# Small memsets on the Pool queue between the indirect gathers of the neighbour-sum stages

A Trainium2 kernel in raw Bass, reviewed for correctness before it was run.

## The reference

~~~python
import numpy as np
import jax
import jax.numpy as jnp
def _softmax(x, axis=-1):
    return jax.nn.softmax(x, axis=axis)
def _gelu(x):
    return jax.nn.gelu(x, approximate=True)
def _silu(x):
    return jax.nn.silu(x)
def _sigmoid(x):
    return jax.nn.sigmoid(x)
def _layernorm(x, axis=-1, eps=1e-05):
    m = jnp.mean(x, axis=axis, keepdims=True)
    v = jnp.var(x, axis=axis, keepdims=True)
    return (x - m) / jnp.sqrt(v + eps)
def _scatter_add(tgt, idx, src, axis=0):
    return tgt.at[idx].add(src)
def _segment_sum(src, seg, n):
    return jax.ops.segment_sum(src, seg, n)
kernel_name = 'mk_gnn_resnorm_d4_gnn_r8_01b8b1'
def setup_inputs(seed: int=0):
    np.random.seed(seed)
    _w = jnp.asarray
    def _rec_inputs():
        import jax
        import jax.numpy as jnp
        _gk = jax.random.key(seed)
        x = -0.0002117 + 1 * jax.random.normal(jax.random.fold_in(_gk, 1), (6250, 256), jnp.float32)
        src = jax.random.randint(jax.random.fold_in(_gk, 2), (100000,), 0, 6250, jnp.int32)
        dst = jax.random.randint(jax.random.fold_in(_gk, 3), (100000,), 0, 6250, jnp.int32)
        _o = jnp.argsort(dst, stable=True)
        src = src[_o]
        dst = dst[_o]
        edge_attr_256 = 5.93493e-05 + 1.00006 * jax.random.normal(jax.random.fold_in(_gk, 13), (100000, 256), jnp.float32)
        edge_weight = jax.random.uniform(jax.random.fold_in(_gk, 15), (100000,), jnp.float32, 0.0, 1)
        return (x, src, dst, edge_attr_256, edge_weight)
    x, src, dst, edge_attr_256, edge_weight = _rec_inputs()
    def _L0_gnn_setup():
        import jax, jax.numpy as jnp
        import numpy as np
        N = 12500
        E = 200000
        IN = 256
        HID = 256
        EPS = 1e-05
        def _bn(h, gamma, beta):
            mean = jnp.mean(h, axis=0)
            var = jnp.var(h, axis=0)
            return gamma * (h - mean) * jax.lax.rsqrt(var + EPS) + beta
        key = jax.random.key(seed)
        ks = jax.random.split(key, 12)
        s_in = 1.0 / np.sqrt(IN)
        s_hid = 1.0 / np.sqrt(HID)
        return {'x': jax.random.normal(ks[0], (N, IN), dtype=jnp.float32), 'edge_index': jax.random.randint(ks[1], (2, E), 0, N, dtype=jnp.int64), 'w1': jax.random.uniform(ks[2], (HID, IN), jnp.float32, -s_in, s_in), 'b1': jax.random.uniform(ks[3], (HID,), jnp.float32, -s_in, s_in), 'g1': jnp.ones((HID,), jnp.float32), 'beta1': jnp.zeros((HID,), jnp.float32), 'wr': jax.random.uniform(ks[4], (HID, HID), jnp.float32, -s_hid, s_hid), 'br': jax.random.uniform(ks[5], (HID,), jnp.float32, -s_hid, s_hid), 'wroot': jax.random.uniform(ks[6], (HID, HID), jnp.float32, -s_hid, s_hid), 'w2': jax.random.uniform(ks[7], (IN, HID), jnp.float32, -s_hid, s_hid), 'b2': jax.random.uniform(ks[8], (IN,), jnp.float32, -s_hid, s_hid), 'g2': jnp.ones((IN,), jnp.float32), 'beta2': jnp.zeros((IN,), jnp.float32)}
    _L0_gnn_all = _L0_gnn_setup()
    _L0_gnn_in = {k: v for k, v in _L0_gnn_all.items() if k in ('w1', 'b1', 'g1', 'beta1', 'wr', 'br', 'wroot', 'w2', 'b2', 'g2', 'beta2')}
    del _L0_gnn_all
    def _L1_gnn_setup():
        import jax, jax.numpy as jnp
        import numpy as np
        N_NODES = 12500
        N_EDGES = 400000
        D_IN = 256
        D_OUT = 256
        key = jax.random.key(seed)
        k1, k2, k3, k4, k5, k6 = jax.random.split(key, 6)
        x = jax.random.normal(k1, (N_NODES, D_IN), dtype=jnp.float32)
        edge_val = jax.random.uniform(k2, (N_EDGES,), dtype=jnp.float32)
        stdv = 1.0 / np.sqrt(D_OUT)
        W = jax.random.uniform(k3, (D_IN, D_OUT), dtype=jnp.float32, minval=-stdv, maxval=stdv)
        b = jax.random.uniform(k4, (D_OUT,), dtype=jnp.float32, minval=-stdv, maxval=stdv)
        edge_row = jax.random.randint(k5, (N_EDGES,), 0, N_NODES, dtype=jnp.int32)
        edge_col = jax.random.randint(k6, (N_EDGES,), 0, N_NODES, dtype=jnp.int32)
        return {'x': x, 'edge_val': edge_val, 'W': W, 'b': b, 'edge_row': edge_row, 'edge_col': edge_col}
    _L1_gnn_all = _L1_gnn_setup()
    _L1_gnn_in = {k: v for k, v in _L1_gnn_all.items() if k in ('W', 'b')}
    del _L1_gnn_all
    def _L2_gnn_setup():
        import jax, jax.numpy as jnp
        import numpy as np
        N, E = (6250, 100000)
        IN_C, HID_C, OUT_C = (256, 256, 256)
        def _gcn_prep(edge_index, n_nodes):
            src = jnp.concatenate([edge_index[0], jnp.arange(n_nodes, dtype=edge_index.dtype)])
            dst = jnp.concatenate([edge_index[1], jnp.arange(n_nodes, dtype=edge_index.dtype)])
            deg = jax.ops.segment_sum(jnp.ones_like(dst, dtype=jnp.float32), dst, num_segments=n_nodes)
            deg_inv_sqrt = jnp.where(deg > 0, jax.lax.rsqrt(jnp.maximum(deg, 1.0)), 0.0)
            norm = deg_inv_sqrt[src] * deg_inv_sqrt[dst]
            return (src, dst, norm)
        def _gcn_layer(x, src, dst, norm, W, b, n_nodes):
            h = x @ W
            msg = h[src] * norm[:, None]
            out = jax.ops.segment_sum(msg, dst, num_segments=n_nodes)
            return out + b
        key = jax.random.key(seed)
        ks = jax.random.split(key, 8)
        x_piece = jax.random.normal(ks[0], (N, IN_C), dtype=jnp.float32)
        edge_index_piece = jax.random.randint(ks[1], (2, E), 0, N, dtype=jnp.int64)
        batch = jnp.zeros((N,), dtype=jnp.int64)
        def glorot(k, fan_in, fan_out):
            s = jnp.sqrt(6.0 / (fan_in + fan_out)).astype(jnp.float32)
            return jax.random.uniform(k, (fan_in, fan_out), jnp.float32, -s, s)
        return {'x_piece': x_piece, 'edge_index_piece': edge_index_piece, 'batch': batch, 'W1': glorot(ks[2], IN_C, HID_C), 'b1': jnp.zeros((HID_C,), jnp.float32), 'W2': glorot(ks[3], HID_C, HID_C), 'b2': jnp.zeros((HID_C,), jnp.float32), 'W3': glorot(ks[4], HID_C, OUT_C), 'b3': jnp.zeros((OUT_C,), jnp.float32)}
    _L2_gnn_all = _L2_gnn_setup()
    _L2_gnn_in = {k: v for k, v in _L2_gnn_all.items() if k in ('W1', 'b1', 'W2', 'b2', 'W3', 'b3')}
    del _L2_gnn_all
    def _L3_gnn_setup():
        import jax, jax.numpy as jnp
        import numpy as np
        N, E, D = (6250, 37500, 256)
        BN_EPS = 1e-05
        def _bn(z, gamma, beta, mean, var):
            return (z - mean) * jax.lax.rsqrt(var + BN_EPS) * gamma + beta
        key = jax.random.key(seed)
        ks = jax.random.split(key, 8)
        s = 1.0 / np.sqrt(D)
        return {'x': jax.random.normal(ks[0], (N, D), dtype=jnp.float32), 'edge_index': jax.random.randint(ks[1], (2, E), 0, N, dtype=jnp.int64), 'edge_attr': jax.random.normal(ks[2], (E, D), dtype=jnp.float32), 'W1': jax.random.normal(ks[3], (D, D), dtype=jnp.float32) * s, 'b1': jnp.zeros((D,), jnp.float32), 'W2': jax.random.normal(ks[4], (D, D), dtype=jnp.float32) * s, 'b2': jnp.zeros((D,), jnp.float32), 'bn1_gamma': jnp.ones((D,), jnp.float32), 'bn1_beta': jnp.zeros((D,), jnp.float32), 'bn1_mean': jnp.zeros((D,), jnp.float32), 'bn1_var': jnp.ones((D,), jnp.float32), 'bn2_gamma': jnp.ones((D,), jnp.float32), 'bn2_beta': jnp.zeros((D,), jnp.float32), 'bn2_mean': jnp.zeros((D,), jnp.float32), 'bn2_var': jnp.ones((D,), jnp.float32)}
    _L3_gnn_all = _L3_gnn_setup()
    _L3_gnn_in = {k: v for k, v in _L3_gnn_all.items() if k in ('W1', 'b1', 'W2', 'b2', 'bn1_gamma', 'bn1_beta', 'bn1_mean', 'bn1_var', 'bn2_gamma', 'bn2_beta', 'bn2_mean', 'bn2_var')}
    del _L3_gnn_all
    return {'x': x, 'src': src, 'dst': dst, 'edge_attr_256': edge_attr_256, 'edge_weight': edge_weight, 'L0_gnn_w1': _L0_gnn_in['w1'], 'L0_gnn_b1': _L0_gnn_in['b1'], 'L0_gnn_g1': _L0_gnn_in['g1'], 'L0_gnn_beta1': _L0_gnn_in['beta1'], 'L0_gnn_wr': _L0_gnn_in['wr'], 'L0_gnn_br': _L0_gnn_in['br'], 'L0_gnn_wroot': _L0_gnn_in['wroot'], 'L0_gnn_w2': _L0_gnn_in['w2'], 'L0_gnn_b2': _L0_gnn_in['b2'], 'L0_gnn_g2': _L0_gnn_in['g2'], 'L0_gnn_beta2': _L0_gnn_in['beta2'], 'L1_gnn_W': _L1_gnn_in['W'], 'L1_gnn_b': _L1_gnn_in['b'], 'L2_gnn_W1': _L2_gnn_in['W1'], 'L2_gnn_b1': _L2_gnn_in['b1'], 'L2_gnn_W2': _L2_gnn_in['W2'], 'L2_gnn_b2': _L2_gnn_in['b2'], 'L2_gnn_W3': _L2_gnn_in['W3'], 'L2_gnn_b3': _L2_gnn_in['b3'], 'L3_gnn_W1': _L3_gnn_in['W1'], 'L3_gnn_b1': _L3_gnn_in['b1'], 'L3_gnn_W2': _L3_gnn_in['W2'], 'L3_gnn_b2': _L3_gnn_in['b2'], 'L3_gnn_bn1_gamma': _L3_gnn_in['bn1_gamma'], 'L3_gnn_bn1_beta': _L3_gnn_in['bn1_beta'], 'L3_gnn_bn1_mean': _L3_gnn_in['bn1_mean'], 'L3_gnn_bn1_var': _L3_gnn_in['bn1_var'], 'L3_gnn_bn2_gamma': _L3_gnn_in['bn2_gamma'], 'L3_gnn_bn2_beta': _L3_gnn_in['bn2_beta'], 'L3_gnn_bn2_mean': _L3_gnn_in['bn2_mean'], 'L3_gnn_bn2_var': _L3_gnn_in['bn2_var']}
def reference(x, src, dst, edge_attr_256, edge_weight, L0_gnn_w1, L0_gnn_b1, L0_gnn_g1, L0_gnn_beta1, L0_gnn_wr, L0_gnn_br, L0_gnn_wroot, L0_gnn_w2, L0_gnn_b2, L0_gnn_g2, L0_gnn_beta2, L1_gnn_W, L1_gnn_b, L2_gnn_W1, L2_gnn_b1, L2_gnn_W2, L2_gnn_b2, L2_gnn_W3, L2_gnn_b3, L3_gnn_W1, L3_gnn_b1, L3_gnn_W2, L3_gnn_b2, L3_gnn_bn1_gamma, L3_gnn_bn1_beta, L3_gnn_bn1_mean, L3_gnn_bn1_var, L3_gnn_bn2_gamma, L3_gnn_bn2_beta, L3_gnn_bn2_mean, L3_gnn_bn2_var):
    import jax
    import jax.numpy as jnp
    def _L0_gnn_ref(x, edge_index, w1, b1, g1, beta1, wr, br, wroot, w2, b2, g2, beta2):
        import jax, jax.numpy as jnp
        import numpy as np
        N = 12500
        E = 200000
        IN = 256
        HID = 256
        EPS = 1e-05
        def _bn(h, gamma, beta):
            mean = jnp.mean(h, axis=0)
            var = jnp.var(h, axis=0)
            return gamma * (h - mean) * jax.lax.rsqrt(var + EPS) + beta
        n = x.shape[0]
        h = _bn(x @ w1.T + b1, g1, beta1)
        src, dst = (edge_index[0], edge_index[1])
        agg = jax.ops.segment_sum(h[src], dst, num_segments=n)
        conv = agg @ wr.T + br + h @ wroot.T
        h = jax.nn.gelu(conv, approximate=False)
        out = _bn(h @ w2.T + b2, g2, beta2) + x
        return out
    def _L1_gnn_ref(x, edge_val, W, b, edge_row, edge_col):
        import jax, jax.numpy as jnp
        import numpy as np
        N_NODES = 12500
        N_EDGES = 400000
        D_IN = 256
        D_OUT = 256
        support = jnp.matmul(x, W)
        gathered = support[edge_col] * edge_val[:, None]
        out = jax.ops.segment_sum(gathered, edge_row, num_segments=x.shape[0])
        return out + b
    def _L2_gnn_ref(x_piece, edge_index_piece, batch, W1, b1, W2, b2, W3, b3):
        import jax, jax.numpy as jnp
        import numpy as np
        N, E = (6250, 100000)
        IN_C, HID_C, OUT_C = (256, 256, 256)
        def _gcn_prep(edge_index, n_nodes):
            src = jnp.concatenate([edge_index[0], jnp.arange(n_nodes, dtype=edge_index.dtype)])
            dst = jnp.concatenate([edge_index[1], jnp.arange(n_nodes, dtype=edge_index.dtype)])
            deg = jax.ops.segment_sum(jnp.ones_like(dst, dtype=jnp.float32), dst, num_segments=n_nodes)
            deg_inv_sqrt = jnp.where(deg > 0, jax.lax.rsqrt(jnp.maximum(deg, 1.0)), 0.0)
            norm = deg_inv_sqrt[src] * deg_inv_sqrt[dst]
            return (src, dst, norm)
        def _gcn_layer(x, src, dst, norm, W, b, n_nodes):
            h = x @ W
            msg = h[src] * norm[:, None]
            out = jax.ops.segment_sum(msg, dst, num_segments=n_nodes)
            return out + b
        n_nodes = x_piece.shape[0]
        src, dst, norm = _gcn_prep(edge_index_piece, n_nodes)
        x = _gcn_layer(x_piece, src, dst, norm, W1, b1, n_nodes)
        x = jax.nn.gelu(x)
        x = _gcn_layer(x, src, dst, norm, W2, b2, n_nodes)
        x = jax.nn.gelu(x)
        x = _gcn_layer(x, src, dst, norm, W3, b3, n_nodes)
        return x
    def _L3_gnn_ref(x, edge_index, edge_attr, W1, b1, W2, b2, bn1_gamma, bn1_beta, bn1_mean, bn1_var, bn2_gamma, bn2_beta, bn2_mean, bn2_var):
        import jax, jax.numpy as jnp
        import numpy as np
        N, E, D = (6250, 37500, 256)
        BN_EPS = 1e-05
        def _bn(z, gamma, beta, mean, var):
            return (z - mean) * jax.lax.rsqrt(var + BN_EPS) * gamma + beta
        src, dst = (edge_index[0], edge_index[1])
        msg = jax.nn.relu(x[src] + edge_attr)
        agg = jax.ops.segment_sum(msg, dst, num_segments=x.shape[0])
        conv_out = x + agg
        h = x + conv_out
        f = _bn(h, bn1_gamma, bn1_beta, bn1_mean, bn1_var)
        f = jax.nn.gelu(f @ W1.T + b1, approximate=False)
        f = f @ W2.T + b2
        return _bn(h + f, bn2_gamma, bn2_beta, bn2_mean, bn2_var)
    edge_index = jnp.stack([src, dst])
    batch0 = jnp.zeros((6250,), jnp.int32)
    x = _layernorm(x + _L0_gnn_ref(x, edge_index, L0_gnn_w1, L0_gnn_b1, L0_gnn_g1, L0_gnn_beta1, L0_gnn_wr, L0_gnn_br, L0_gnn_wroot, L0_gnn_w2, L0_gnn_b2, L0_gnn_g2, L0_gnn_beta2), axis=-1)
    x = _layernorm(x + _L1_gnn_ref(x, edge_weight, L1_gnn_W, L1_gnn_b, src, dst), axis=-1)
    x = _layernorm(x + _L2_gnn_ref(x, edge_index, batch0, L2_gnn_W1, L2_gnn_b1, L2_gnn_W2, L2_gnn_b2, L2_gnn_W3, L2_gnn_b3), axis=-1)
    x = _layernorm(x + _L3_gnn_ref(x, edge_index, edge_attr_256, L3_gnn_W1, L3_gnn_b1, L3_gnn_W2, L3_gnn_b2, L3_gnn_bn1_gamma, L3_gnn_bn1_beta, L3_gnn_bn1_mean, L3_gnn_bn1_var, L3_gnn_bn2_gamma, L3_gnn_bn2_beta, L3_gnn_bn2_mean, L3_gnn_bn2_var), axis=-1)
    return x
_drawn_inputs = setup_inputs
def setup_inputs(seed=0):
    import zlib
    import numpy as np
    out = dict(_drawn_inputs(seed))
    spreads = {'L0_gnn_g1': (1.0, 0.2),
     'L0_gnn_beta1': (0.0, 0.1),
     'L0_gnn_g2': (1.0, 0.2),
     'L0_gnn_beta2': (0.0, 0.1),
     'L2_gnn_b1': (0.0, 0.1),
     'L2_gnn_b2': (0.0, 0.1),
     'L2_gnn_b3': (0.0, 0.1),
     'L3_gnn_b1': (0.0, 0.8),
     'L3_gnn_b2': (0.0, 0.676),
     'L3_gnn_bn1_gamma': (1.0, 0.2),
     'L3_gnn_bn1_beta': (0.0, 0.8),
     'L3_gnn_bn1_mean': (0.0, 0.8),
     'L3_gnn_bn1_var': (1.0, 0.2),
     'L3_gnn_bn2_gamma': (1.0, 0.2),
     'L3_gnn_bn2_beta': (0.0, 0.785),
     'L3_gnn_bn2_mean': (0.0, 0.702),
     'L3_gnn_bn2_var': (1.0, 0.2)}
    factors = {'L0_gnn_b1': 8.0, 'L0_gnn_br': 8.0, 'L0_gnn_b2': 8.0}
    for name, (base, spread) in spreads.items():
        noise = np.random.default_rng([zlib.crc32(name.encode()), seed]).standard_normal(out[name].shape)
        drawn = base * np.exp(spread * noise) if base else spread * noise
        out[name] = jnp.asarray(drawn.astype(out[name].dtype))
    for name, factor in factors.items():
        out[name] = (out[name] * factor).astype(out[name].dtype)
    return out
~~~

## The kernel before

This version passed the check below.

Parts that the change does not touch are left out, as marked.

~~~python
from contextlib import ExitStack
import concourse.bass as bass
from concourse import mybir
P = 128
ALU = mybir.AluOpType
ACT = mybir.ActivationFunctionType
ET = mybir.EngineType
F32 = mybir.dt.float32
I32 = mybir.dt.int32
U16 = mybir.dt.uint16
EPS = 1e-5
ds = bass.ds
BATCH = 4
SLOTS = 64
GROUPS = SLOTS // BATCH
ONEHOTS = 8
EAS = 8
BEHIND = 4
BANKS = 4
WORDS = 8
REC_U = 4
def gnn_kernel(nc, a, out):
    N, D = a["x"].shape
    E = a["src"].shape[0]
    T = -(-N // P)
    LAST = N - (T - 1) * P
    NP = T * P
    DH = D // P
    W = D + 1
    B = -(-E // P)
    KT = -(-B // P)
    KLAST = B - (KT - 1) * P
    NAT = KT * P
    PAIRS = -(-(B + T) // (2 * BATCH)) * (2 * BATCH)
    HALF = PAIRS // 2
    QB = PAIRS // BATCH
    GB = -(-B // BATCH)
    TT = T + 1
    PAD = T * P
    assert DH == 2 and HALF <= 512 and PAD > N and SLOTS >= T + 3 + 2 * BATCH
    assert WORDS == 2 * BATCH and SLOTS * W < 1 << 16 and B < 1 << 16 and SLOTS & (SLOTS - 1) == BANKS & (BANKS - 1) == 0
    sums = [nc.dram_tensor(f"sums_by_src{j}", (NP + P, D), F32).ap() for j in range(BATCH)]
    rec_u_dram = nc.dram_tensor("records_put_in_order", (KT * P * P, REC_U), I32).ap()
    table = {k: nc.dram_tensor(f"table_{k}", (NP, D), F32).ap() for k in ("g0", "g1", "g2", "x3")}
    table["x"] = a["x"]
    with ExitStack() as ctx:
        def sb(name, shape, dt=F32):
            return ctx.enter_context(nc.sbuf_tensor(name, shape, dt))
        sems = {}
        def sm(name):
            if name not in sems:
                sems[name] = ctx.enter_context(nc.semaphore(name))
            return sems[name]
        acc4 = ctx.enter_context(nc.psum_tensor("acc4", [P, BANKS * 512], F32))
        high = [ctx.enter_context(nc.psum_tensor(f"bank{i}", [P, 512], F32)) for i in range(BANKS, 8)]
        bank = [acc4[:, i * 512:(i + 1) * 512] for i in range(BANKS)] + [h[:, :] for h in high]
        X = sb("X", [P, T * D])
        H = sb("H", [P, T * D])
        ring = sb("ring", [P, SLOTS * W])
        ring_v = ring[:, :].rearrange("p (s w) -> p s w", w=W)
        idx = {"dst": sb("idx_dst", [P, B], I32)}
        dl = {"dst": sb("dl_dst", [P, PAIRS])}
        prow = {"dst": sb("prow_dst", [1, QB * WORDS], U16)}
        lasts = {"dst": sb("lasts_dst", [1, QB * 2], U16)}
        need = {"dst": sb("need_dst", [1, 2 * P], U16)}
        need_cols = sb("need_cols", [P, 4])
        tile_end = {"dst": sb("tile_end_dst", [1, TT], I32)}
        onehot = sb("onehot", [P, ONEHOTS, P])
        wt = {k: sb(f"wt_{k}", [P, DH, D]) for k in "abcd"}
        iota_row = sb("iota_row", [P, P])
        ident = sb("ident", [P, P])
        below = sb("below", [P, P])
        upto = sb("upto", [P, P])
        ones = sb("ones", [P, P])
        bias = sb("bias", [P, 3, D])
        stats = sb("stats", [P, DH, T * 6])
        ln_stats = stats[:, 0, :]
        pcol = sb("pcol", [P, 7, DH])
        kcol = sb("kcol", [P, KT])
        ln_w = sb("ln_w", [P, 3, T])
        mean = sb("mean", [P, T])
        std = sb("std", [P, T])
        rstd = sb("rstd", [P, T])
        deg = sb("deg", [P, T])
        dis = sb("dis", [P, T])
        bn_mv = sb("bn_mv", [P, DH, 2])
        bn_s = sb("bn_s", [P, 5, DH])
        unsorted = sb("unsorted", [1, 1], I32)
        dcol = sb("dcol", [P, 1])
        cols = {"dst": sb("cols_dst", [P, 6])}
        cols_i = sb("cols_i", [P, 2], I32)
        E1 = sb("E1", [P, max(3 * PAIRS + PAIRS // 2, EAS * D + B)])
        src_q, w_q = E1[:, 0:PAIRS], E1[:, PAIRS:2 * PAIRS]
        to_q = E1[:, 2 * PAIRS:3 * PAIRS].bitcast(I32)
        y_at = E1[0:1, 3 * PAIRS:3 * PAIRS + PAIRS // 2].bitcast(U16)
        EA = E1[:, 0:EAS * D].rearrange("p (s d) -> p s d", d=D)
        wnat3 = E1[:, 6 * D:10 * D].rearrange("p (q h d) -> p q h d", q=2, h=DH)
        eid = E1[:, EAS * D:EAS * D + B].bitcast(I32)
        idx_ap = {"dst": idx["dst"][:, :]}
        dl_ap = {"dst": dl["dst"][:, :]}
        def nat(i, dt=F32):
            part = H[:, i * NAT:(i + 1) * NAT]
            return part if dt == F32 else part.bitcast(dt)
        dstf, srcf, w_n = (nat(i) for i in range(3))
        src_i, dst_i, next_i = (nat(i, I32) for i in range(3, 6))
        key, mask, scan, slot_f = (nat(i) for i in range(6, 10))
        first, same = dstf, nat(3)
        node_tile, node_lane = (H[:, 11 * NAT + 512 + i * NAT:11 * NAT + 512 + (i + 1) * NAT] for i in range(2))
        nextf = scan
        cnt = H[:, 11 * NAT:11 * NAT + 64]
        cnt_d = H[:, 11 * NAT + 64:11 * NAT + 128]
        base = H[:, 11 * NAT + 128:11 * NAT + 192]
        bc = {"dst": H[:, 11 * NAT + 256:11 * NAT + 512]}
        mask_i = mask.bitcast(I32)
        sel = H[:, 4 * NAT:4 * NAT + KT * PAIRS].rearrange("p (j c) -> p j c", j=KT)
        scr = {"dst": {"b": X[:, 0:PAIRS], "oh": X[:, PAIRS:2 * PAIRS], "t": X[:, 2 * PAIRS:3 * PAIRS], "sel": sel}}
        assert KT * PAIRS <= 7 * NAT and 13 * NAT + 512 <= T * D
        pre = [X[:, (3 + KT) * PAIRS + i * NAT:(3 + KT) * PAIRS + (i + 1) * NAT] for i in range(3)]
        assert (3 + KT) * PAIRS + 3 * NAT <= T * D
        stage_rec = ring[:, 0:16 * REC_U].bitcast(I32).rearrange("p (s w) -> p s w", w=REC_U)
        stage_rec_f = ring[:, 0:16 * REC_U].rearrange("p (s w) -> p s w", w=REC_U)
        stage_idx = ring[:, 16 * REC_U:16 * REC_U + 16].bitcast(I32)
        XR = ring[:, 0:T * D]
        wnat = ring[:, T * D:T * D + 4 * DH * D].rearrange("p (q h d) -> p q h d", q=4, h=DH)
        TMP0 = T * D + 4 * DH * D
        NTMP = (SLOTS * W - TMP0) // D
        assert NTMP >= 6
        def tmp(i):
            return ring[:, TMP0 + i * D:TMP0 + (i + 1) * D]
        aT0 = [tmp(0), tmp(1)]
        dg = [tmp(2)[:, 0:P], tmp(2)[:, P:2 * P]]
        c_bc = [tmp(3)[:, 0:P], tmp(3)[:, P:2 * P], tmp(4)[:, 0:P], tmp(4)[:, P:2 * P]]
        zero = tmp(6)
        assert NTMP >= 7
        diag, eqw, cT = (ring[:, i * 2 * BATCH * P:(i + 1) * 2 * BATCH * P].rearrange("p (s j) -> p s j", j=P) for i in range(3))
        rows_at = 3 * 2 * BATCH * P
        rows = ring[:, rows_at:rows_at + 4 * BATCH * D].rearrange("p (s d) -> p s d", d=D)
        GT = 4
        part = ring[:, 0:2 * BATCH * GT * D].rearrange("p (h j c) -> p h j c", j=BATCH, c=GT * D)
        assert 2 * BATCH * GT * D <= T * D
        assert rows_at + 4 * BATCH * D <= T * D
        def buf4(i):
            return [ring[:, (4 * i + j) * D:(4 * i + j + 1) * D] for j in range(4)]
        aT, gA, gB, hT, mT = (buf4(i) for i in range(5))
        Z = ring[:, 20 * D:20 * D + 8 * D]
        block = ctx.enter_context(nc.Block())
        def tile(buf, t):
            return buf[:, t * D:(t + 1) * D]
        def chunk(buf, h):
            return buf[:, h * P:(h + 1) * P]
        AGGS = [("dst", "x"), ("src", "y"), ("dst", "g0"), ("dst", "g1"), ("dst", "g2"), ("dst", "x3")]
        def landing(n, k):
            n -= n > 1
            size = lambda kk: min(BATCH, B - kk * BATCH)
            g = k % GROUPS
            each = sum(size(kk) for kk in range(g, GB, GROUPS))
            return sm(f"gathered{g}"), 16 * (n * each + sum(size(kk) for kk in range(g, k + 1, GROUPS)))
        def before_stage(n):
            return n - (n > 1)
        def written(name):
            return sm(f"written_{name}"), 16 * T
        @block.sync
        def _(sp):
            def load(dst, src, sem):
                sp.dma_start(dst, src).then_inc(sem, 16)
            def by_blocks(dst, src, skip, sem):
                v = dst.rearrange("p (j e) -> p j e", j=KT)
                full = (KT - 1) * P * P
                load(v[:, 0:KT - 1, :], src[skip:skip + full].rearrange("(j p e) -> p j e", p=P, e=P), sem)
                rows = (E - skip - full) // P
                at = skip + full + rows * P
                load(v[0:rows, KT - 1, :], src[skip + full:at].rearrange("(p e) -> p e", e=P), sem)
                load(v[rows:rows + 1, KT - 1, 0:E - at], src[at:E].rearrange("(p e) -> p e", p=1), sem)
            def columns(i, name):
                with nc.allow_non_contiguous_dma(reason="256 words"):
                    load(pcol[:, i, :], a[name].rearrange("(h p) -> p h", p=P), sm("cols_in"))
            def row(to, name, sem):
                load(to, a[name].rearrange("(o d) -> o d", o=1).to_broadcast((P, D)), sem)
            def weights(k, name):
                load(wt[k][:, :, :], a[name].rearrange("(h k) n -> k h n", k=P), sm("weights_in"))
            def free_slots(n, k):
                if 0 <= k < GB - GROUPS:
                    last_pair = sp.value_load(need[AGGS[n][0]][0:1, k:k + 1], min_val=1, max_val=PAIRS + 1)
                    sp.wait_ge(sm(f"summed{n}"), last_pair)
                    sp.sem_inc(sm("freed"), 1)
            def relay(n):
                for k in range(GB):
                    sp.wait_ge(*landing(n, k))
                    sp.sem_inc(sm(f"landed{n}"), min(BATCH, B - k * BATCH))
                    if k == BEHIND and n == 0:
                        sp.wait_ge(sm("tables_done"), n + 1)
                    free_slots(n, k - BEHIND)
            def store_table(name, src, ready, base=0):
                for t in range(T):
                    sp.wait_ge(ready, base + t + 1)
                    sp.dma_start(table[name][t * P:(t + 1) * P, :], src(t)).then_inc(sm(f"written_{name}"), 16)
            sp.wait_ge(sm("fills"), 1)
            by_blocks(dst_i, a["dst"], 0, sm("dst_in"))
            by_blocks(next_i, a["dst"], 1, sm("dst_in"))
            by_blocks(src_i, a["src"], 0, sm("src_in"))
            by_blocks(w_n, a["edge_weight"], 0, sm("src_in"))
            sp.wait_ge(sm("dst_in"), 96)
            sp.wait_ge(sm("src_in"), 96)
            sp.wait_ge(sm("disorder_known"), 1)
            disorder = sp.value_load(unsorted[0:1, 0:1], min_val=0, max_val=E)
            with sp.If(disorder > 0):
                sp.wait_ge(sm("put_in_order"), 1)
                with nc.allow_non_contiguous_dma(reason="a word of each record"):
                    for f, to in enumerate((dst_i, src_i, w_n.bitcast(I32))):
                        for j in range(KT):
                            sp.dma_start(to[:, j * P:(j + 1) * P],
                                         rec_u_dram[j * P * P:(j + 1) * P * P, f:f + 1].rearrange("(p e) w -> p (e w)", p=P))\
                              .then_inc(sm("taken_back"), 16)
                    sp.wait_ge(sm("idx_ready"), 1)
                    for b in range(0, B, 32):
                        n = min(32, B - b)
                        sp.dma_start(idx["dst"][:, b:b + n],
                                     rec_u_dram[b * P:(b + n) * P, 1:2].rearrange("(b e) w -> e (b w)", e=P))\
                          .then_inc(sm("taken_back"), 16)
                sp.wait_ge(sm("taken_back"), 16 * (KT * 3 + -(-B // 32)))
            sp.sem_inc(sm("edges_ready"), 1)
            for i, name in enumerate(("b1", "g1", "beta1", "br", "b2", "g2", "beta2")):
                columns(i, "L0_gnn_" + name)
            relay(0)
            sp.wait_ge(sm("summed0"), PAIRS + 1)
            sp.wait_ge(sm("xr_free"), 1)
            for q, name in enumerate(("L0_gnn_w1", "L0_gnn_wr", "L0_gnn_wroot", "L0_gnn_w2")):
                load(wnat[:, q, :, :], a[name].rearrange("(h o) k -> o h k", o=P), sm("wnat_in"))
            for t in range(T):
                n = min(P, N - t * P)
                load(tile(XR, t)[0:n, :], a["x"][t * P:t * P + n, :], sm("x_in"))
            sp.wait_ge(sm("conv_weights"), 1)
            weights("c", "L1_gnn_W")
            row(bias[:, 1, :], "L1_gnn_b", sm("b_in"))
            for j in range(BATCH):
                sp.dma_start(sums[j][0:NP, :].rearrange("(p t) d -> p t d", t=T),
                             zero.unsqueeze(1).to_broadcast((P, T, D))).then_inc(sm("sums_in0"), 16)
            sp.wait_ge(sm("y_product"), T)
            weights("a", "L2_gnn_W1")
            weights("b", "L2_gnn_W2")
            weights("c", "L2_gnn_W3")
            sp.wait_ge(sm("seed_rows"), T)
            sp.wait_ge(sm("z_shifted"), T)
            for i in range(3):
                row(bias[:, i, :], f"L2_gnn_b{i + 1}", sm("b_in"))
            for j in range(BATCH):
                sp.wait_ge(sm(f"added{j}"), 16 * QB)
            for g in range(-(-T // GT)):
                t0, t1 = g * GT, min(T, (g + 1) * GT)
                if g >= 2:
                    sp.wait_ge(sm("sum_kept"), g - 1)
                for j in range(BATCH):
                    load(part[:, g % 2, j, 0:(t1 - t0) * D],
                         sums[j][0:NP, :].rearrange("(p t) d -> p (t d)", t=T)[:, t0 * D:t1 * D], sm(f"sums_in{g % 2}"))
            store_table("g0", lambda t: tile(H, t), sm("ln1_own"))
            relay(2)
            store_table("g1", lambda t: tile(H, t), sm("gcn_rows"))
            relay(3)
            store_table("g2", lambda t: tile(H, t), sm("gcn_rows"), T)
            sp.wait_ge(sm("gcn_rows"), 2 * T)
            for q, name in enumerate(("L3_gnn_W1", "L3_gnn_W2")):
                load(wnat3[:, q, :, :], a[name].rearrange("(h o) k -> o h k", o=P), sm("weights_in"))
            for i, name in enumerate(("b1", "bn1_gamma", "bn1_beta", "bn1_mean", "bn1_var")):
                columns(i, "L3_gnn_" + name)
            for i, name in enumerate(("bn2_gamma", "bn2_beta", "bn2_mean", "bn2_var", "b2")):
                row(E1[:, i * D:(i + 1) * D], "L3_gnn_" + name, sm("bn2_in"))
            relay(4)
            store_table("x3", lambda t: tile(X, t), sm("ln2_rows"))
            disorder = sp.value_load(unsorted[0:1, 0:1], min_val=0, max_val=E)
            sp.wait_ge(sm("ffn_const"), 1)
            with sp.If(disorder == 0):
                for k in range(GB):
                    if k >= 2:
                        sp.wait_ge(sm("landed5"), (k - 1) * BATCH)
                    for b in range(k * BATCH, min(B, (k + 1) * BATCH)):
                        n = min(P, E - b * P)
                        sp.dma_start(EA[0:n, b % EAS, :], a["edge_attr_256"][b * P:b * P + n, :])\
                          .then_inc(sm(f"ea_in{k % 2}"), 16)
            with sp.Else():
                with nc.allow_non_contiguous_dma(reason="a word of each record"):
                    step = 32
                    for b in range(0, B, step):
                        n = min(step, B - b)
                        sp.dma_start(eid[:, b:b + n], rec_u_dram[b * P:(b + n) * P, 3:4].rearrange("(b e) w -> e (b w)", e=P))\
                          .then_inc(sm("eid_in"), 16)
                sp.wait_ge(sm("eid_in"), 16 * -(-B // step))
                sp.sem_inc(sm("eid_ready"), 1)
            for t in range(T):
                n = min(P, N - t * P)
                sp.wait_ge(sm("ln3_rows"), t + 1)
                sp.dma_start(out[t * P:t * P + n, :], tile(X, t)[0:n, :]).then_inc(sm("out_written"), 16)
            sp.wait_ge(sm("out_written"), 16 * T)
        @block.gpsimd
        def _(pool):
            chains = {"pool_chain": 0, "order_chain": 0}
            def link(ins, chain="pool_chain"):
                chains[chain] += 1
                ins.then_inc(sm(chain), 1)
                pool.wait_ge(sm(chain), chains[chain])
            gp = nc.gpsimd
            gp.memset(ones[:, :], 1.0)
            link(gp.memset(ident[:, :], 0.0))
            link(gp.affine_select(out=ident[:, :], in_=ident[:, :], compare_op=ALU.not_equal, fill=1.0,
                                  base=0, pattern=[[-1, P]], channel_multiplier=1))
            pool.sem_inc(sm("constants"), 1)
            gp.affine_select(out=below[:, :], in_=ones[:, :], compare_op=ALU.is_gt, fill=0.0,
                             base=0, pattern=[[1, P]], channel_multiplier=-1)
            gp.affine_select(out=upto[:, :], in_=ones[:, :], compare_op=ALU.is_ge, fill=0.0,
                             base=0, pattern=[[1, P]], channel_multiplier=-1)
            gp.iota(kcol[:, :], [[P, KT]], 0, channel_multiplier=1, allow_small_or_imprecise_dtypes=True)
            gp.iota(scr["dst"]["b"], [[1, PAIRS]], 0, channel_multiplier=0, allow_small_or_imprecise_dtypes=True)
            link(gp.iota(iota_row[:, :], [[1, P]], 0, channel_multiplier=0, allow_small_or_imprecise_dtypes=True))
            gp.memset(ring_v[:, :, D], 1.0)
            link(gp.iota(slot_f, [[P * P, KT], [1, P]], 1, channel_multiplier=P, allow_small_or_imprecise_dtypes=True))
            pool.sem_inc(sm("constants"), 1)
            def put_in_order():
                pool.wait_ge(sm("base_ready"), 1)
                pool.wait_ge(sm("src_in"), 96)
                p0, p1, slot = pre
                link(gp.tensor_copy(slot, slot_f), "order_chain")
                for t in range(T):
                    link(gp.tensor_scalar(p0, key, float(t), None, ALU.is_equal), "order_chain")
                    src, to, s = p0, p1, 1
                    link(gp.tensor_copy(mask, p0), "order_chain")
                    while s < NAT:
                        gp.tensor_tensor(to[:, s:NAT], src[:, s:NAT], src[:, 0:NAT - s], ALU.add)
                        link(gp.tensor_copy(to[:, 0:s], src[:, 0:s]), "order_chain")
                        src, to, s = to, src, 2 * s
                    link(gp.tensor_scalar(src, src, base[:, t:t + 1], None, ALU.add), "order_chain")
                    link(gp.tensor_tensor(src, src, slot, ALU.subtract), "order_chain")
                    link(gp.tensor_tensor(src, src, mask, ALU.mult), "order_chain")
                    link(gp.tensor_tensor(slot, slot, src, ALU.add), "order_chain")
                link(gp.tensor_scalar(slot, slot, -1.0, None, ALU.add), "order_chain")
                link(gp.tensor_scalar(p0, slot_f, -1.0, float(E - 1), ALU.add, ALU.min), "order_chain")
                with pool.Fori(0, NAT // 16) as i:
                    cols = ds(i * 16, 16)
                    gp.tensor_copy(stage_idx, slot[:, cols])
                    gp.tensor_copy(stage_rec[:, :, 0], dst_i[:, cols])
                    gp.tensor_copy(stage_rec[:, :, 1], src_i[:, cols])
                    gp.tensor_copy(stage_rec_f[:, :, 2], w_n[:, cols])
                    gp.tensor_copy(stage_rec[:, :, 3], p0[:, cols]).then_inc(sm("staged"), 1)
                    pool.wait_ge(sm("staged"), i + 1)
                    pool.sem_inc(sm("spaced"), 1)
                    for j in range(16):
                        pool.indirect_dma_start(
                            out=rec_u_dram[:, :], out_offset=bass.IndirectOffsetOnAxis(ap=stage_idx[:, j:j + 1], axis=0),
                            in_=stage_rec[:, j, :], in_offset=None).then_inc(sm("put"), 16)
                    pool.wait_ge(sm("put"), i * 256 + 256)
                    pool.sem_inc(sm("spaced"), 1)
                pool.sem_inc(sm("put_in_order"), 1)
            def gather(n, features=False):
                which, name = AGGS[n]
                if n > 2:
                    pool.wait_ge(sm(f"summed{n - 1}"), PAIRS + 1)
                for k in range(GB):
                    if k >= GROUPS:
                        if n < 5:
                            pool.wait_ge(sm("freed"), before_stage(n) * (GB - GROUPS) + k - GROUPS + 1)
                        else:
                            pool.wait_ge(sm(f"summed{n}"), (k + 1) * BATCH - SLOTS + T)
                    here = range(k * BATCH, min(B, (k + 1) * BATCH))
                    if features:
                        if k >= 2:
                            pool.wait_ge(sm("landed5"), (k - 1) * BATCH)
                        for b in here:
                            pool.indirect_dma_start(
                                out=EA[:, b % EAS, :], out_offset=None, in_=a["edge_attr_256"][:, :],
                                in_offset=bass.IndirectOffsetOnAxis(ap=eid[:, b:b + 1], axis=0)).then_inc(sm(f"ea_in{k % 2}"), 16)
                    for b in here:
                        pool.indirect_dma_start(
                            out=ring_v[:, b % SLOTS, 0:D], out_offset=None, in_=table[name][:, :],
                            in_offset=bass.IndirectOffsetOnAxis(ap=idx_ap[which][:, b:b + 1], axis=0))\
                            .then_inc(landing(n, k)[0], 16)
            pool.wait_ge(sm("disorder_known"), 1)
            disorder = pool.value_load(unsorted[0:1, 0:1], min_val=0, max_val=E)
            with pool.If(disorder > 0):
                put_in_order()
            pool.wait_ge(sm("idx_ready"), 1)
            pool.wait_ge(sm("edges_ready"), 1)
            gather(0)
            pool.wait_ge(sm("rows_known"), 2)
            pool.wait_ge(sm("sums_in0"), 16 * BATCH)
            for k in range(QB):
                pool.wait_ge(sm("rows_out"), k + 1)
                for j in range(BATCH):
                    q = k * BATCH + j
                    if k:
                        pool.wait_ge(sm(f"added{j}"), 16 * k)
                    pool.indirect_dma_start(
                        out=sums[j][:, :], out_offset=bass.IndirectOffsetOnAxis(ap=to_q[:, q:q + 1], axis=0),
                        in_=rows[:, q % (4 * BATCH), :], in_offset=None, compute_op=ALU.add).then_inc(sm(f"added{j}"), 16)
            for n, name in ((2, "g0"), (3, "g1"), (4, "g2")):
                pool.wait_ge(*written(name))
                gather(n)
            pool.wait_ge(*written("x3"))
            disorder = pool.value_load(unsorted[0:1, 0:1], min_val=0, max_val=E)
            with pool.If(disorder == 0):
                gather(5)
            with pool.Else():
                pool.wait_ge(sm("eid_ready"), 1)
                gather(5, features=True)
            pool.wait_ge(sm("summed5"), PAIRS + 1)
            for t in range(T):
                pool.wait_ge(sm("evicted5"), t + 1)
                if t >= 8:
                    pool.wait_ge(sm("ffn_v"), t - 7)
                z = tile(Z, t % 8)
                link(gp.tensor_tensor(z, tile(H, t), bias[:, 1, :], ALU.mult))
                gp.tensor_tensor(z, z, tile(X, t), ALU.add).then_inc(sm("ffn_z"), 1)
        @block.tensor
        def _(pe):
            def turn(to, src):
                for h in range(DH):
                    last = pe.transpose(chunk(to, h), chunk(src, h), ident[:, :])
                return last
            def to_features(to, pairs, more=()):
                for o in range(DH):
                    steps = [(wk[:, k, o * P:(o + 1) * P], chunk(val, k)) for wk, val in pairs for k in range(DH)]
                    steps += [(chunk(row_, o), val) for row_, val in more]
                    for i, (wk, val) in enumerate(steps):
                        last = pe.matmul(chunk(to, o), wk, val, start=(i == 0), stop=(i == len(steps) - 1))
                return last
            def to_nodes(to, wk, val):
                for k in range(DH):
                    last = pe.matmul(to[:, 0:D], chunk(val, k), wk[:, k, :], start=(k == 0), stop=(k == DH - 1))
                return last
            def one(to, w_, v, start=True, stop=True):
                return pe.matmul(to, w_, v, start=start, stop=stop, skip_group_check=True)
            def tile_starts(k, which):
                c = cols[which]
                pe.wait_ge(sm("counted"), k + 1)
                one(bank[6][:, 0:TT], below[:, :], cnt_d[:, 0:TT], True, False)
                one(bank[6][:, 0:TT], ones[:, :], cnt[:, 0:TT], False, True)
                one(bank[7][0:TT, 0:1], cnt[:, 0:TT], ones[:, 0:1])
                one(bank[7][0:TT, 1:2], cnt[:, 1:TT + 1], ones[:, 0:1]).then_inc(sm("starts_mm"), 1)
            def tile_pairs(k, which):
                nb = cols[which][0:TT, 3:4]
                pe.wait_ge(sm("blocks_known"), k + 1)
                one(bank[7][0:TT, 0:1], below[0:TT, 0:TT], nb)
                one(bank[7][0:TT, 1:2], upto[0:TT, 0:TT], nb)
                one(bank[7][0:1, 2:2 + TT], nb, upto[0:TT, 0:TT]).then_inc(sm("pairs_mm"), 1)
            def pair_tables(k, which, vals):
                s = scr[which]
                pe.wait_ge(sm("pairs_marked"), k + 1)
                for i in range(2):
                    half = s["oh"][0:TT, i * HALF:(i + 1) * HALF]
                    one(bank[4 + i][:, 0:HALF], bc[which][0:TT, 0:P], half)
                    last = one(bank[6 + i][:, 0:HALF], bc[which][0:TT, P:2 * P], half)
                last.then_inc(sm("tables_mm"), 1)
                pe.wait_ge(sm("selected"), k + 1)
                pe.wait_ge(sm("need_counted"), k + 1)
                for v, val in enumerate(vals):
                    for i in range(2):
                        for j in range(KT):
                            n = P if j < KT - 1 else KLAST
                            last = pe.matmul(bank[(4, 6, 0)[v] + i][:, 0:HALF], val[0:n, j * P:(j + 1) * P],
                                             s["sel"][0:n, j, i * HALF:(i + 1) * HALF], start=(j == 0), stop=(j == KT - 1))
                last.then_inc(sm("tables_mm"), 1)
                for i in range(2):
                    last = one(bank[2][0:1, i * P:(i + 1) * P], need_cols[:, i:i + 1], ident[:, :])
                last.then_inc(sm("need_mm"), 1)
            def turn_edges(src, banks):
                for j in range(KT):
                    n = P if j < KT - 1 else KLAST
                    last = pe.transpose(bank[banks[j // 4]][:, j % 4 * P:j % 4 * P + n], src[0:n, j * P:(j + 1) * P],
                                        ident[0:n, 0:n])
                return last
            def arm(n):
                for i in range(BANKS):
                    for c in range(3):
                        last = one(bank[i][:, c * P:(c + 1) * P], ones[:, :], ident[:, :], start=(c == 0))
                last.then_inc(sm("armed"), 1)
                pe.sem_inc(sm(f"summed{n}"), 1)
            def sum_pairs(n, between=None):
                which, name = AGGS[n]
                width = W if n == 0 else D
                for q in range(QB):
                    if between is not None:
                        between(q)
                    _, words = nc.values_load_multi_w_load_instructions(
                        prow[which][0:1, WORDS * q:WORDS * (q + 1)], engines=[ET.PE], min_val=0, max_val=(SLOTS - 1) * W,
                        skip_runtime_bounds_check_because="made of clamped numbers")
                    pe.wait_ge(sm("onehot_ready"), before_stage(n) * QB + q + 1)
                    for j in range(BATCH):
                        slot = nc.s_assert_within(words[j], 0, (SLOTS - 1) * W,
                                                  skip_runtime_bounds_check_because="a block's number modulo the ring")
                        to = nc.s_assert_within(words[BATCH + j], 0, (BANKS - 1) * 512,
                                                skip_runtime_bounds_check_because="a tile's number modulo the banks")
                        pe.matmul(acc4[:, ds(to, width)], onehot[:, (q * BATCH + j) % ONEHOTS, :], ring[:, ds(slot, width)],
                                  start=False, stop=True, skip_group_check=True).then_inc(sm(f"summed{n}"), 1)
            pe.wait_ge(sm("constants"), 1)
            pe.wait_ge(sm("turnable"), 1)
            turn_edges(srcf, (4, 5)).then_inc(sm("idx_turned"), 1)
            pe.wait_ge(sm("constants"), 2)
            pe.wait_ge(sm("disorder_counted"), 1)
            one(bank[7][:, 0:1], ones[:, :], dcol[:, :]).then_inc(sm("disorder_mm"), 1)
            tile_starts(0, "dst")
            tile_pairs(0, "dst")
            pe.wait_ge(sm("idx_ready"), 1)
            pe.wait_ge(sm("src_kept"), 1)
            pair_tables(0, "dst", [dstf, srcf, w_n])
            pe.wait_ge(sm("tables_done"), 1)
            arm(0)
            def rows_of_pairs(q):
                if q == 160:
                    pe.wait_ge(sm("rows_known"), 1)
                    for i in range(2):
                        for j in range(KT):
                            n = P if j < KT - 1 else KLAST
                            last = pe.matmul(bank[4 + i][:, 0:HALF], first[0:n, j * P:(j + 1) * P],
                                             sel[0:n, j, i * HALF:(i + 1) * HALF], start=(j == 0), stop=(j == KT - 1))
                    last.then_inc(sm("rows_mm"), 1)
            sum_pairs(0, rows_of_pairs)
            pe.wait_ge(sm("evicted0"), T)
            pe.wait_ge(sm("wnat_in"), 64)
            for q in range(4):
                for k in range(DH):
                    for o in range(DH):
                        last = pe.transpose(bank[4 + q][:, k * D + o * P:k * D + (o + 1) * P],
# ... lines 520 to 689 left out
        def _(act):
# ... lines 691 to 698 left out
            def sum_tiles(n, into, seed):
# ... lines 700 to 702 left out
                for t in range(BANKS):
                    seed(t, bank[t][:, 0:width]).then_inc(sm(f"cleared{n}"), 1)
                if into is H and n < 5:
                    act.wait_ge(*written(name))
                for t in range(T):
# ... lines 708 to 780 left out
            def gcn(l):
                base = l * T
                lag = 2
                for i in range(T + lag):
                    if i < T:
# ... lines 786 to 788 left out
                        sc.copy(aT[i % 4], bank[4 + i % 4][:, 0:D]).then_inc(sm("gcn_aT"), 1)
                    if i >= lag and l < 2:
                        t = i - lag
                        act.wait_ge(sm("gcn_taken"), base + t + 1)
# ... lines 793 to 1248 left out
_INS = ["x", "src", "dst", "edge_attr_256", "edge_weight",
# ... lines 1250 to 1255 left out
def kernel(**inputs):
# ... lines 1257 to 1262 left out
    for name in _INS:
        arr = _np.ascontiguousarray(inputs[name])
        arrays[f"in_{name}_dram"] = arr
        args[name] = nc.dram_tensor(f"in_{name}_dram", arr.shape, _mybir.dt.from_np(arr.dtype), kind="ExternalInput").ap()
    n, d = inputs["x"].shape
    out = nc.dram_tensor("out_0_dram", (n, d), _mybir.dt.float32, kind="ExternalOutput").ap()
# ... lines 1269 to 1272 left out
~~~

## The change

The gathers for one neighbour sum are issued from GpSimd as a long run of indirect DMAs, four blocks per group. The change spaces them out. After each gathered block from the second group onward, GpSimd fills a small scratch tile `spacer` of `[P, 8]`, so that an ordinary engine instruction stands between two descriptor generations. This applies to the four gathers of stages 0, 2, 3 and 4; the last stage, with its two branches, stays as it was.

~~~diff
--- before.py
+++ after.py
@@ -86,8 +86,9 @@
         bn_mv = sb("bn_mv", [P, DH, 2])
         bn_s = sb("bn_s", [P, 5, DH])
         unsorted = sb("unsorted", [1, 1], I32)
         dcol = sb("dcol", [P, 1])
+        spacer = sb("spacer", [P, 8])
         cols = {"dst": sb("cols_dst", [P, 6])}
         cols_i = sb("cols_i", [P, 2], I32)
         E1 = sb("E1", [P, max(3 * PAIRS + PAIRS // 2, EAS * D + B)])
         src_q, w_q = E1[:, 0:PAIRS], E1[:, PAIRS:2 * PAIRS]
@@ -370,8 +371,10 @@
                         pool.indirect_dma_start(
                             out=ring_v[:, b % SLOTS, 0:D], out_offset=None, in_=table[name][:, :],
                             in_offset=bass.IndirectOffsetOnAxis(ap=idx_ap[which][:, b:b + 1], axis=0))\
                             .then_inc(landing(n, k)[0], 16)
+                        if k > 0 and n < 5:
+                            gp.memset(spacer[:, :], 0.0)
             pool.wait_ge(sm("disorder_known"), 1)
             disorder = pool.value_load(unsorted[0:1, 0:1], min_val=0, max_val=E)
             with pool.If(disorder > 0):
                 put_in_order()
~~~

## The check

The check is the build for the chip, then a run in the instruction-level simulator with its race detector on. The run must end, and the outputs must be finite and agree with the reference within bounds. The ways it can end:

A. it passes
B. a data race: two accesses to the same memory (SBUF, PSUM or DRAM) that nothing orders, a PSUM bank conflict among them
C. a semaphore race: a wait that different increments can meet, or an increment or clear that is not ordered with a wait and can change what the wait sees
D. deadlock or hang: instructions wait on each other for ever, whether the build finds the cycle, the simulator stops, or the run times out
E. NaN or inf turns up in an output or on the way
F. wrong values: finite, but they differ from the reference by more than the check allows
G. a read of memory that was never written or still holds another tile's data, or an access out of bounds
H. the build refuses the kernel: no space, an operand or instruction that the hardware rules do not allow, or a check of the builder such as low-precision accumulation
I. the chip stops the program with an error

## The review, before the run

**Dimensions.** N=6250, so T=49. E=100000, so B=782, KT=7, PAIRS=832, QB=208, GB=196 and GROUPS=16. `if k > 0 and n < 5` adds 778 memsets per gather. Gathers 0, 2, 3 and 4 use it, about 3112 in all.

**SBUF space.** The large tensors are X and H at 50176 bytes per partition each, ring at 65792 and E1 at 2912 words, or 11648. Adding the `wt` tiles, onehot, idx, dl, prow, bias, stats and the small tiles gives about 211.2 KB raw. With 32-byte rounding it is about 211.5 KB. The Trainium skill page on SBUF puts the usable partition at about 208 KiB, or 212992 bytes. `spacer` needs 32 bytes and over 1 KB is left. With 128-byte rounding the total without `spacer` would be about 212.7 KB.

**Shifted addresses.** `cols`, `cols_i` and E1 move up by the size of `spacer`. E1 is viewed as I32 and U16, and a 32-byte shift keeps both aligned.

**Who touches `spacer`.** Only `gp.memset(spacer[:, :], 0.0)` writes it. Nothing reads it, no DMA names it, and no view overlaps it. No other engine can conflict with it, and no value from it reaches an output.

**Write after write on Pool (least trusted place).** Consecutive memsets write the same 32 bytes per partition with no `link` and no wait between them. For n=0 and k from 1 to 15 there is not even a `freed` wait in the stream. Elsewhere this block links dependent Pool work, for example `link(gp.tensor_tensor(z, tile(H, t), bias[:, 1, :], ALU.mult))` before the add that reads `z`.

That pattern is a read after a write, where the later instruction may start before the earlier one has landed. Here there are only writes. Each Q7 core serves the same 16 partitions every time and takes instructions in order. All writes store the same zero.

The code already relies on in-order completion on Pool. `kcol`'s iota carries no increment and is covered by the later linked iota. PE likewise writes one accumulator repeatedly without waits, although that could be a special case for PE. A detector that demanded a semaphore for every same-engine overlap of writes would refuse this line, so the risk stays open.

**Semaphores.** The memset increments nothing. `gathered{g}` still counts 16 per DMA, because `.then_inc(landing(n, k)[0], 16)` stays on the DMA. The `freed` targets `before_stage(n) * (GB - GROUPS) + k - GROUPS + 1` are unchanged, as are `landed`, `summed` and `pool_chain`.

**Ring slots.** Within any one of the gathers of stages 0, 2, 3 and 4, a slot is filled a second time only after `pool.wait_ge(sm("freed"), ...)`, issued at the head of each group from k=16. The memset follows the DMA and does not move that wait. `idx_ap` is read by the DMAs and not touched by the memset.

**Progress.** A memset waits for nothing, so no new cycle arises. `relay(n)` on SP still sees each group land, and the first 16 groups still issue without a free slot. About 3100 eight-element memsets add too little time to run out the clock.

**Control flow.** `gather(5)` is the only gather call inside `pool.If` and `pool.Else`. The `n < 5` test keeps memsets out of both. `gp` is bound before `gather` is called.

**Operands.** A float32 Pool memset into SBUF over 128 partitions is already used for `ones` and the ring's last column. PSUM is not involved. The build should accept it.

**Numerics.** The gathered rows, one-hot matmuls and scatter-adds are as in the passing version.

Chances: A 0.66, B 0.23, C 0.01, D 0.03, E 0.01, F 0.01, G 0.01, H 0.03, I 0.01.

Forecast: A

## The result

The version failed with a data race.

~~~text
RaceCondition: Single-core race (core 0)
WRITE(spacer) without proper synchronization with prior op WRITE(spacer) which is Pool instruction #21, but this WRITE is only synchronized with Pool instructions through #15.
Prior Instruction I-13506 :  PL Memset out=[dt.float32@spacer_set:[[8, 128], [1, 8]]] mode=Const constant=0 
Current Instruction I-13510 :  PL Memset out=[dt.float32@spacer_set:[[8, 128], [1, 8]]] mode=Const constant=0 
~~~

## The repair

A later version passed the same check. Against the failing version:

~~~diff
--- before.py
+++ after.py
@@ -287,19 +287,19 @@
                 sp.wait_ge(sm("eid_in"), 16 * -(-B // step))
                 sp.sem_inc(sm("eid_ready"), 1)
             for t in range(T):
                 n = min(P, N - t * P)
                 sp.wait_ge(sm("ln3_rows"), t + 1)
                 sp.dma_start(out[t * P:t * P + n, :], tile(X, t)[0:n, :]).then_inc(sm("out_written"), 16)
             sp.wait_ge(sm("out_written"), 16 * T)
         @block.gpsimd
         def _(pool):
-            chains = {"pool_chain": 0, "order_chain": 0}
+            chains = {"pool_chain": 0, "order_chain": 0, "paced": 0}
             def link(ins, chain="pool_chain"):
                 chains[chain] += 1
                 ins.then_inc(sm(chain), 1)
                 pool.wait_ge(sm(chain), chains[chain])
             gp = nc.gpsimd
             gp.memset(ones[:, :], 1.0)
             link(gp.memset(ident[:, :], 0.0))
             link(gp.affine_select(out=ident[:, :], in_=ident[:, :], compare_op=ALU.not_equal, fill=1.0,
                                   base=0, pattern=[[-1, P]], channel_multiplier=1))
@@ -367,19 +367,19 @@
                             pool.indirect_dma_start(
                                 out=EA[:, b % EAS, :], out_offset=None, in_=a["edge_attr_256"][:, :],
                                 in_offset=bass.IndirectOffsetOnAxis(ap=eid[:, b:b + 1], axis=0)).then_inc(sm(f"ea_in{k % 2}"), 16)
                     for b in here:
                         pool.indirect_dma_start(
                             out=ring_v[:, b % SLOTS, 0:D], out_offset=None, in_=table[name][:, :],
                             in_offset=bass.IndirectOffsetOnAxis(ap=idx_ap[which][:, b:b + 1], axis=0))\
                             .then_inc(landing(n, k)[0], 16)
                         if k > 0 and n < 5:
-                            gp.memset(spacer[:, :], 0.0)
+                            link(gp.memset(spacer[:, :], 0.0), "paced")
             pool.wait_ge(sm("disorder_known"), 1)
             disorder = pool.value_load(unsorted[0:1, 0:1], min_val=0, max_val=E)
             with pool.If(disorder > 0):
                 put_in_order()
             pool.wait_ge(sm("idx_ready"), 1)
             pool.wait_ge(sm("edges_ready"), 1)
             gather(0)
             pool.wait_ge(sm("rows_known"), 2)
             pool.wait_ge(sm("sums_in0"), 16 * BATCH)
~~~

## Which parts matter

Each of these was run through the same check:

- only the part of the repair at lines 296 to 296 (from `chains = {"pool_chain": 0, "order_chain": 0}`) of the failing version: failed with a data race, as before

## Why

**The fault.** The added line is `gp.memset(spacer[:, :], 0.0)` inside the loop `for b in here:` of `gather`. Every execution writes the whole of `spacer`, and within a group nothing makes one execution wait for the one before. The memset increments no semaphore, so no later wait can stand for its completion directly.

**The order of events.** Take stage 0, group k=1, which holds blocks 4 to 7. Pool issues the indirect DMA for block 4, then a memset of `spacer`. It then issues the indirect DMA for block 5 and a second memset of the same bytes. No `wait_ge` stands between the two memsets. The DMA's `.then_inc(landing(n, k)[0], 16)` raises a `gathered` semaphore, which Pool does not wait on here.

For the stages that run the memset, the only wait in this loop nest is at the head of a group, on `freed`, and only when `k >= GROUPS`. Even there it cannot order the four blocks within one group. By the count, 778 memsets run in each of the stages 0, 2, 3 and 4, and nothing orders neighbours within a group.

**How the message follows.** The tool counts Pool instructions and, for each access, how far Pool's earlier work is known to be complete. The later memset is "only synchronized with Pool instructions through #15", while the earlier memset is "Pool instruction #21". The earlier write is past the point that any wait covers, so the pair is reported. Both instructions are printed with the same output pattern and the same constant. Program order on Pool does not count as ordering for this check, and neither does the equality of the stored value.

**The repair.** The line that removes the fault is `link(gp.memset(spacer[:, :], 0.0), "paced")`. `link` adds an increment to the memset, then makes Pool wait until the semaphore reaches the running count. Each memset has therefore completed before Pool issues the next gather, and so before the next memset. That is real ordering and does not merely hide the pair from the checker.

The other line adds `"paced": 0` to `chains`. Run alone, it failed with the same data race, since a new dictionary entry issues no instruction. It is still needed with the `link` line as written: `chains[chain] += 1` would raise a `KeyError` for an unknown name. That combination was not run.

The counts hold because `link` counts when the code is built. `n < 5` keeps these memsets out of `gather(5)`, which sits inside `pool.If` and `pool.Else`. A counted wait after a branch not taken would expect increments that never came.

Deleting the memset also removes the race, as the version before the change passed without it. Linking on the default `pool_chain` was not run.

**Not settled.** The message does not say which block or stage the reported pair belongs to, nor what instruction #15 is. Nothing shown says whether the gathers were really spaced out, or whether a memset without a wait would have spaced them at all.

## On a chip

Probably only the checker objects: every memset stores the same zero, nothing in the printed code reads `spacer`, and so no order of the writes can change a result. The Trainium skill's GPSIMD page describes the harm of unsynchronised Pool instructions as a read of partitions that a different core wrote, and no such read exists here. No chip run is shown.

## The review in hindsight

The review named the cause and the place: it called the unlinked memsets the least trusted part, said that no wait stood between them, and gave B 0.23. It still chose A.

The step that went wrong is "The code already relies on in-order completion on Pool. `kcol`'s iota carries no increment and is covered by the later linked iota." That shows something weaker: the wait on the later linked iota covers the earlier iota. It does not show that an instruction may overwrite an earlier one's bytes with no wait between them. "All writes store the same zero" answers whether the result changes, while the check asks whether anything orders the two accesses.

The rest of the Pool block would have shown the difference. Its neighbours without a wait between them write disjoint memory: `below`, `upto` and `kcol`; `to[:, s:NAT]` and `to[:, 0:s]`; the separate words of `stage_rec`. Where bytes are written again, as `ident` is by the `affine_select`, or `z` by the second `tensor_tensor`, a `link` or a wait comes between. The new memset was the first exception in the printed Pool code, and no line there supported letting it pass.

## What to carry to other kernels

When an instruction is added to a loop in hand-synchronised code, check it against its own previous trip: two Pool writes to the same bytes with no wait between them are reported by the race detector here, even when they store the same constant and nothing reads it. This is not shown for every engine: the accumulating matmuls on PE write the same PSUM with no wait between them, and the version before the change passed. A scratch tile written only for pacing is not exempt. When judging whether the detector accepts program order on an engine, do not count a passing pair of unwaited instructions that have no overlap in memory, or of which neither writes the shared bytes; such pairs prove nothing about it.
